# A change to a kernel

A Trainium2 kernel in raw Bass. Each change is traced through the code before it is run; then its result is given, and at the end why.

## The inputs

From the reference program:

~~~python
kernel_name = 'mk_flamingo_gated_d2_seqx_r4_555cb6'
~~~

The reference program's inputs, by name, type and shape:

~~~text
x: float32 [1, 2048, 256]
ctx_768: float32 [1, 1601, 192]
g_xattn: float32 [2]
g_ffn: float32 [2]
L0_xattn_Wq: float32 [256, 256]
L0_xattn_bq: float32 [256]
L0_xattn_Wkv: float32 [512, 192]
L0_xattn_bkv: float32 [512]
L0_xattn_Wo: float32 [256, 256]
L0_xattn_bo: float32 [256]
L0_ffn_gate_w: float32 [8, 256]
L0_ffn_shared_gate: float32 [512, 256]
L0_ffn_shared_up: float32 [512, 256]
L0_ffn_shared_down: float32 [256, 512]
L0_ffn_r_gate: float32 [8, 512, 256]
L0_ffn_r_up: float32 [8, 512, 256]
L0_ffn_r_down: float32 [8, 256, 512]
L1_xattn_Wq: float32 [256, 256]
L1_xattn_bq: float32 [256]
L1_xattn_Wk: float32 [192, 256]
L1_xattn_bk: float32 [256]
L1_xattn_Wv: float32 [192, 256]
L1_xattn_bv: float32 [256]
L1_xattn_W1: float32 [256, 512]
L1_xattn_b1: float32 [512]
L1_xattn_W2: float32 [512, 256]
L1_xattn_b2: float32 [256]
L1_ffn_Wg: float32 [256, 8]
L1_ffn_bg: float32 [8]
L1_ffn_W1: float32 [8, 256, 512]
L1_ffn_b1: float32 [8, 512]
L1_ffn_W2: float32 [8, 512, 256]
L1_ffn_b2: float32 [8, 256]
L1_ffn_gamma: float32 [256]
L1_ffn_beta: float32 [256]
~~~

## The kernel

This version passes the check below. Parts that the changes do not touch are left out, as marked.

~~~python
from contextlib import ExitStack
import concourse.bass as bass
from concourse import mybir
F32 = mybir.dt.float32
BF16 = mybir.dt.bfloat16
I32 = mybir.dt.int32
U32 = mybir.dt.uint32
ALU = mybir.AluOpType
ACT = mybir.ActivationFunctionType
AX = mybir.AxisListType
P = 128
S, D = 2048, 256
M, C = 1601, 192
# ... lines 14 to 20 stand in the diff
NC = -(-M // P)
MP = NC * P
CH = C // 2
QB = 512
NB = S // QB
TB = QB // P
HG = 4
NG = H // HG
KB = MP // 4
# ... lines 30 to 32 left out
SHIFT = 3
STEPS = NG * NC * 2
# ... lines 35 to 40 stand in the diff
SAFE = 40.0
KSLOT = [0, 1, 2, 0, 1, 0]
QSLOT = [0, 1, 2, 1, 2, 2]
RUNS = [(0, 0, 0, 3), (3, 0, 1, 2), (5, 0, 2, 1)]
NL = 2 * (S // P) // 4
class Layer:
    def __init__(self, n):
# ... lines 48 to 50 left out
        self.slots = self.top * NT
        self.tiles = self.slots + E - 1
        self.tiles += 1 - self.tiles % 2
        self.experts = E + (n == 0)
def build(nc, a, out):
    ctx = ExitStack()
    with ctx:
        def sb(name, shape, dt=F32):
            return ctx.enter_context(nc.sbuf_tensor(name, shape, dt))
        layers = [Layer(0), Layer(1)]
# ... lines 61 to 74 stand in the diff
        ones = sb("ones", [P, P])
        head_sum = sb("head_sum", [P, H])
# ... lines 77 to 80 left out
        tops = sb("tops", [1, 4])
        unsafe = sb("unsafe", [P, 1], I32)
        iota8 = sb("iota8", [P, E])
        iota_tile = sb("iota_tile", [P, 48])
# ... lines 85 to 106 left out
        work = sb("work", [P, 5632])
        def view(region, at, shape, dt=F32):
            n = 1
            for s in shape:
                n *= s
            words = n if dt != BF16 else n // 2
            v = region[:, at:at + words]
            if dt != F32:
                v = v.bitcast(dt)
            if len(shape) == 2:
                v = v.rearrange("p (a b) -> p a b", b=shape[1])
            elif len(shape) == 3:
                v = v.rearrange("p (a b c) -> p a b c", b=shape[1], c=shape[2])
            return v, at + words
        q2, at = view(arena, 0, [H, QB], BF16)
        k2, at = view(arena, at, [H, MP], BF16)
        v_aug, at = view(arena, at, [NC, H, VW])
        PROBS = at
        probs, at = [None] * RING, PROBS
# ... lines 126 to 129 left out
        at = PROBS
# ... lines 131 to 136 left out
        at = 0
# ... lines 138 to 140 left out
        rest, at = view(work, at, [KD, QB])
        squares, at = view(work, at, [2, KD, QB], BF16)
        at = 0
# ... lines 144 to 147 left out
        pv_sb, at = view(work, at, [QB])
        sums, at = view(work, at, [QB])
        o_norm, at = view(work, at, [2, QB])
        oT, at = view(work, at, [KD, QB])
        hidT, at = view(work, at, [4, QB])
        y_tmp, at = view(work, at, [2 * D])
        G = KD * F
        g_shared, at = view(arena, 0, [KD, F])
        u_shared, at = view(arena, at, [KD, F])
        d_shared, at = view(arena, at, [4, D])
        w_gate, w_up, w_down, at = [None] * 2, None, None, 3 * G
        w_gate[0], at = view(arena, at, [E, KD, F])
        w_up, at = view(arena, at, [E, KD, F])
# ... lines 161 to 163 left out
        eb2, at = view(arena, at, [E, D])
        sh_hT, at = view(arena, PROBS, [4, QB])
        sh_act, at = view(arena, at, [2, QB])
# ... lines 167 to 172 stand in the diff
        rxT = [[halves(t) for t in (hidT[:, 0:KD, :], hidT[:, KD:2 * KD, :], w1[:, :, :],
# ... lines 174 to 187 stand in the diff
            rows_out[i], at = view(work, at, [D])
        for i in range(2):
            w_now[i][0], _ = view(arena, i * G, [KD, F])
        w_now[0][1], _ = view(arena, 2 * G, [KD, F])
        w_now[1][1], at = view(work, at, [KD, F])
        at = 2 * KD * QB
# ... lines 194 to 200 left out
        rest1, _ = view(work, KD * QB, [KD, KB])
        TS = 2 * NT
        lg = sb("lg", [P, NT, E])
        mx = sb("mx", [P, NT, 8])
        ix = sb("ix", [P, NT, 8], U32)
        ixf = sb("ixf", [P, NT, 8])
        wts = sb("wts", [P, 3, NT])
        oh = sb("oh", [P, TS, E])
        tot = sb("tot", [P, TS, E])
        scan = [view(work, i * TS * E, [TS, E])[0] for i in range(2)]
        ends = [sb(f"ends{i}", [P, E]) for i in range(2)]
# ... lines 212 to 218 stand in the diff
        ps = ctx.enter_context(nc.psum_tensor("ps", [P, 8, 512], F32))
        sems = {}
        def sem(name):
            if name not in sems:
                sems[name] = nc.alloc_semaphore(name)
            return sems[name]
# ... lines 225 to 243 left out
        s_zero, s_set, s_pads = keep("zero_set"), keep("consts_set"), keep("context_padded")
# ... lines 245 to 271 left out
        def load_k2(eng, l, g, done):
            rows = k_img[l].rearrange("j d h s -> (j d) h s")
            for i, kj, _, n in RUNS:
                eng.dma_start(k2[i * DH:(i + n) * DH, HG * g:HG * g + HG, :],
                              rows[kj * DH:(kj + n) * DH, HG * g:HG * g + HG, :]).then_inc(done, 16)
# ... lines 277 to 298 left out
        def spread_ones(eng, done, n=1):
            eng.wait_ge(s_kones, 2 * n)
# ... lines 301 to 308 stand in the diff
            nc.vector.memset(ones[:, :], 1.0).then_inc(s_set, 1)
            for l in range(2):
                nc.vector.memset(norms[l][:, :], 0.0).then_inc(s_set, 1)
        def consts_pool(pool):
            chain = Chain(pool, "const_chain")
            chain(nc.gpsimd.memset(ident[:, :], 0.0))
            nc.gpsimd.affine_select(out=ident[:, :], in_=ident[:, :], compare_op=ALU.not_equal, fill=1.0,
                                    base=0, pattern=[[-1, P]], channel_multiplier=1).then_inc(s_id, 1)
            chain(nc.gpsimd.memset(below[:, :], 0.0))
            nc.gpsimd.affine_select(out=below[:, :], in_=below[:, :], compare_op=ALU.is_ge, fill=1.0,
# ... lines 319 to 328 stand in the diff
        def norm_rows(step, src, dst, n=TB):
            for t in range(n):
# ... lines 331 to 335 left out
            step(nc.vector.tensor_scalar(var_e[:, 0:n], mv[:, 0:n, 1], EPS, None, ALU.add))
# ... lines 337 to 350 left out
        def layer(L):
            l = L.n
            NTL, T = L.tiles, L.slots
            s_w, s_xn, s_rs, s_m1p = sem(f"attn_weights{l}"), sem(f"xn{l}"), sem(f"rest{l}"), sem(f"mid_parts{l}")
            s_xt, s_xtc = sem(f"xn_transposed{l}"), sem(f"xnT_copied{l}")
            s_pr, s_hi, s_sp = sem(f"projected{l}"), sem(f"high_parts{l}"), sem(f"split{l}")
            s_po = [sem(f"parts_stored{l}_{i}") for i in range(PARTS)]
# ... lines 358 to 360 left out
            s_k2, s_q2 = [sem(f"k2_in{l}_{g}") for g in range(NG)], [sem(f"q2_in{l}_{g}") for g in range(NG)]
            s_ctx = [sem(f"ctx_in{l}_{i}") for i in range(2)]
# ... lines 363 to 368 left out
            def load_q2(eng, at, g, done=None):
                cols = bass.ds(at, QB)
                rows = q_img[l].rearrange("r d h s -> (r d) h s")
# ... lines 372 to 377 left out
            with nc.Block() as block:
                @block.sync
                def _(sp):
# ... lines 381 to 387 left out
                    if l == 0:
# ... lines 389 to 404 left out
                        sp.wait_ge(s_zero, 1)
                        for i in range(2):
                            sp.dma_start(shift_dram[i].rearrange("r h s -> (r h) s").rearrange("a (n s) -> a n s", n=4),
                                         zero[0:SHIFT * H, 0:D].bitcast(BF16).unsqueeze(1)
                                         .broadcast_to([SHIFT * H, 4, 2 * D])).then_inc(s_sz, 16)
# ... lines 410 to 434 left out
                    sp.wait_ge(s_w, 16 * (5 if L.mlp else 3))
                @block.scalar
                def _(act):
# ... lines 438 to 487 left out
                def _(pe):
# ... lines 489 to 560 left out
                    if l == 0:
                        pe.wait_ge(s_xtc, NB)
# ... lines 563 to 572 left out
                def _(dve):
# ... lines 574 to 580 left out
                    def item(n):
# ... lines 582 to 596 left out
                        nc.vector.tensor_tensor(part[i][2][:, :, 0:w], rest[:, :, 0:w], part[i][1][:, :, 0:w],
                                                ALU.subtract).then_inc(s_sp, 1)
# ... lines 599 to 629 left out
                def _(pool):
# ... lines 631 to 637 left out
            s_m1, s_m2, s_m3 = [sem(f"max_part{l}_{i}") for i in range(3)]
# ... lines 639 to 646 left out
            with nc.Block() as block:
# ... lines 648 to 650 left out
                def _(sp):
# ... lines 652 to 677 left out
                def _(pe):
                    with asked(pe):
                        keys_in(pe, [0])
                        pe.wait_ge(s_ku, 48 * (NG - 1))
                        def head(h, first):
                            pe.wait_ge(s_hq, 48 if first else h * 48 + 48)
                            for t in range(NT):
                                bank = 4 * (t % 2)
                                if t >= 2:
                                    pe.wait_ge(s_mm, t - 1 if first else h * NT + t - 1)
# ... lines 688 to 693 left out
                            pe.wait_ge(s_mm, NT if first else h * NT + NT)
                            nc.tensor.transpose(ps[0:NT, 0, 0:P], top_neg, ident[:, :]).then_inc(s_mt, 1)
                            pe.wait_ge(s_mc, 1 if first else h + 1)
# ... lines 697 to 700 left out
                def _(dve):
                    with asked(dve):
                        def head(h, first):
                            for t in range(NT):
                                dve.wait_ge(s_ms, t + 1 if first else h * NT + t + 1)
                                nc.vector.tensor_reduce(top_neg[:, t:t + 1], ps[:, 4 * (t % 2):4 * (t % 2) + 4, 0:MW],
                                                        AX.XY, ALU.max, negate=True).then_inc(s_mm, 1)
                            dve.wait_ge(s_mt, 1 if first else h + 1)
                            nc.vector.tensor_copy(max_full, ps[0:NT, 0, 0:P]).then_inc(s_mc, 1)
                            dve.wait_ge(s_mc, 1 if first else h + 1)
# ... lines 711 to 713 left out
                            dve.wait_ge(s_m1, 1 if first else h + 1)
                            nc.vector.tensor_tensor(max_rest, max_full, max_parts[0], ALU.subtract).then_inc(s_m2, 1)
                            dve.wait_ge(s_m2, 1 if first else h + 1)
                            nc.vector.tensor_copy(max_parts[1], max_rest).then_inc(s_m3, 1)
                            dve.wait_ge(s_m3, 1 if first else h + 1)
                            nc.vector.tensor_tensor(max_parts[2], max_rest, max_parts[1], ALU.subtract
                                                    ).then_inc(s_mo, 1)
                        head(0, True)
                        with dve.Fori(1, H) as h:
# ... lines 723 to 738 stand in the diff
                                            sem(f"k1_squared{l}"), sem(f"k1_summed{l}"))
            s_kr, s_km, s_kl, s_kd = (sem(f"k1_rest{l}"), sem(f"k1_mid{l}"), sem(f"k1_low{l}"),
                                      [sem(f"k1_parts_out{l}_{i}") for i in range(2)])
            NO = 2 + (4 if L.mlp else 0)
# ... lines 743 to 756 left out
            with nc.Block() as block:
                @block.tensor
                def _(pe):
# ... lines 760 to 823 left out
                    def turn(b, k, out):
# ... lines 825 to 835 left out
                    def route(b, w):
                        if w == 30:
                            pe.wait_ge(s_u, b * NG + 2)
                            pe.wait_ge(s_ends, b)
                            turn(b - 1, 0, ps[:, 7, :]).then_inc(s_full7, 1)
                        elif w == 32:
                            pe.wait_ge(s_read7, use(b, NO))
                            turn(b - 1, 1, ps[:, 7, :]).then_inc(s_full7, 1)
# ... lines 844 to 858 left out
                    def last_turn():
                        pe.wait_ge(s_ends, NB)
                        pe.wait_ge(s_u, NB * NG - 1)
                        for k in range(KD):
                            last = turn(NB - 1, k, ps[:, 5 + k, :])
                        last.then_inc(s_rt, 1)
                    def last_logits():
                        pe.wait_ge(s_rc, KD)
                        logits(NB - 1, ps[:, 5, :]).then_inc(s_lg, 1)
                    def counts():
                        pe.wait_ge(s_oh, NB)
# ... lines 870 to 875 stand in the diff
                            pe.wait_ge(s_hm, n - 1)
# ... lines 877 to 881 left out
                    def shared_down(b):
                        if b == 0:
                            pe.wait_ge(s_read7, use(NB, NO - 1))
# ... lines 885 to 902 left out
                    if l == 1:
                        for w in range(NC + 1):
                            tail(NB, w)
# ... lines 906 to 911 stand in the diff
                            shared_up(0, f)
                        tail(NB, 10)
                        tail(NB, 11)
                        shared_up(0, 3)
                        tail(NB, 12)
                        tail(NB, 13)
# ... lines 918 to 927 left out
                        counts()
                        shared_up(2, 2)
                        shared_up(2, 3)
                        shared_up(3, 0)
# ... lines 932 to 937 stand in the diff
                        k_item(0)
# ... lines 939 to 943 left out
                def _(act):
                    for b in range(NB):
# ... lines 946 to 955 left out
                    def last_turn():
                        act.wait_ge(s_rt, 1)
                        for k in range(KD):
                            nc.scalar.activation(rxT[l][NB - 1][k], ps[:, 5 + k, :], ACT.Copy).then_inc(s_rc, 1)
# ... lines 960 to 979 left out
                    def k_item(n):
                        for ko in range(KD):
                            act.wait_ge(s_kp, n * KD + ko + 1)
                            if n >= 2 and ko == 0:
                                act.wait_ge(s_kl, n - 1)
                                act.wait_ge(s_kd[n % 2], 48)
# ... lines 986 to 991 left out
                    if l == 1:
                        last_turn()
                        act.wait_ge(s_mx, NB)
                        nc.scalar.activation(wts[:, 0, :], wts[:, 2, :], ACT.Exp).then_inc(s_ex, 1)
                    else:
# ... lines 997 to 1006 left out
                        act.wait_ge(s_mx, NB)
                        nc.scalar.activation(wts[:, 0, :], mx[:, :, 0], ACT.Exp, scale=-1.0).then_inc(s_ex, 1)
# ... lines 1009 to 1016 left out
                def _(dve):
# ... lines 1018 to 1021 left out
                    def group(b, g):
# ... lines 1023 to 1032 left out
                        nc.vector.tensor_tensor(o_norm[:, g % 2, :], pv_sb, sums, ALU.mult).then_inc(s_on, 1)
                        dve.drain()
                    def tail(b, now, first_group=None):
                        group(now, NG - 1)
                        k = 0
                        if L.mlp:
                            for f in range(4):
                                dve.wait_ge(s_full7, use(b, k))
                                nc.vector.tensor_scalar(hidT[:, f, :], ps[:, 7, :], b1[:, f:f + 1], 0.0,
                                                        ALU.add, ALU.max).then_inc(s_read7, 1)
                                k += 1
                        for pair in range(2):
                            dve.wait_ge(s_full7, use(b, k))
                            nc.vector.tensor_tensor(y_tmp.rearrange("p (t d) -> p t d", d=D),
                                                    ps[:, 7, :].rearrange("p (t d) -> p t d", d=D), b2[:, :, :],
                                                    ALU.add).then_inc(s_read7, 1)
                            dve.wait_ge(s_read7, use(b, k))
                            rows = x[:, now * TB + 2 * pair:now * TB + 2 * pair + 2, :]
                            nc.vector.scalar_tensor_tensor(out=rows, in0=y_tmp.rearrange("p (t d) -> p t d", d=D),
                                                           scalar=tg, in1=rows, op0=ALU.mult,
                                                           op1=ALU.add).then_inc(s_xup[pair], 1)
# ... lines 1054 to 1059 left out
                        norm_rows(step, tile(x), tile(xn)).then_inc(s_ends, 1)
# ... lines 1061 to 1064 left out
                    def route(b):
                        ts = range(b * TB, (b + 1) * TB)
                        rows = slice(b * TB, (b + 1) * TB)
# ... lines 1068 to 1074 left out
                        else:
                            last = nc.vector.tensor_tensor(lg[:, rows, :], got_logits,
                                                           rb[:, :].unsqueeze(1).broadcast_to([P, TB, E]), ALU.add)
                        if b < NB - 1:
# ... lines 1079 to 1083 left out
                        for t in ts:
# ... lines 1085 to 1091 stand in the diff
                            for t in ts:
                                last = nc.vector.tensor_scalar(oh[:, k * NT + t, :], iota8[:, :], ixf[:, t, k:k + 1],
                                                               None, ALU.is_equal)
                                if k == 0 and t == ts[0]:
                                    last.then_inc(s_mx, 1)
                        last.then_inc(s_oh, 1)
                    dve.wait_ge(s_rw, 16 * (1 + l))
                    for b in range(NB):
# ... lines 1100 to 1110 left out
                    dve.wait_ge(s_ex, 1)
# ... lines 1112 to 1115 left out
                    else:
                        for t in range(NT):
                            last = nc.vector.tensor_scalar(xn[:, t, :], xn[:, t, :], wts[:, 2, t:t + 1], None, ALU.mult)
                        last.then_inc(s_xs, 1)
                    dve.wait_ge(s_cnt, 1)
# ... lines 1121 to 1137 left out
                    while step_ < E:
                        nc.vector.tensor_copy(ends[1 - j][:, 0:step_], ends[j][:, 0:step_])
                        chain(nc.vector.tensor_tensor(ends[1 - j][:, step_:E], ends[j][:, step_:E],
                                                      ends[j][:, 0:E - step_], ALU.add))
                        j, step_ = 1 - j, 2 * step_
                    end = ends[j]
                    chain(nc.vector.tensor_tensor(padc[:, 1, :], end[:, :], padc[:, 0, :], ALU.subtract))
                    chain(nc.vector.tensor_tensor(other[:, 0:T, :], incl[:, 0:T, :], tot[:, 0:T, :], ALU.subtract))
                    chain(nc.vector.tensor_tensor(incl[:, 0:T, :], before, other[:, 0:T, :], ALU.add))
                    chain(nc.vector.tensor_tensor(other[:, 0:T, :], incl[:, 0:T, :],
# ... lines 1148 to 1160 stand in the diff
                        if f == 0:
# ... lines 1162 to 1168 stand in the diff
                            for t in range(TB):
                                n = TB * b + t
                                dve.wait_ge(s_sd, n + 1)
# ... lines 1172 to 1177 stand in the diff
                                                    ).then_inc(s_kr, 1)
                            dve.wait_ge(s_kr, n + 1)
                            nc.vector.tensor_copy(part1[n % 2][1], rest1).then_inc(s_km, 1)
                            dve.wait_ge(s_km, n + 1)
                            nc.vector.tensor_tensor(part1[n % 2][2], rest1, part1[n % 2][1], ALU.subtract
# ... lines 1183 to 1189 left out
                def _(sp):
# ... lines 1191 to 1206 left out
                    for i in range(PARTS):
                        sp.wait_ge(s_po[i], stored(i, len(items)))
# ... lines 1209 to 1217 stand in the diff
                        for g in range(NG):
                            sp.wait_ge(s_qk, b * STEPS + 2 * NC * (g + 1))
                            if b < NB - 1:
                                load_q2(sp, (b + 1) * QB, g)
                            else:
# ... lines 1223 to 1228 stand in the diff
                        for e in range(E):
                            load_gate(sp, e)
                        for e in range(E):
                            load_up(sp, e)
                        for e in range(DOWN_KEPT):
                            load_down(sp, e)
# ... lines 1235 to 1240 stand in the diff
                            load_down(sp, e)
                        for n in range(4):
                            sp.wait_ge(s_kl, n + 1)
                            store_parts(sp, k_img[1], part1[n % 2], slice(n * KB, (n + 1) * KB), False, s_kd[n % 2])
# ... lines 1245 to 1248 left out
                    else:
                        for e in range(E):
                            load_down(sp, e)
                            load_biases(sp, e)
# ... lines 1253 to 1261 stand in the diff
                        for b in range(GP):
                            for f in range(4):
                                n = 4 * b + f
                                pool.wait_ge(s_sa, n + 1)
                                nc.gpsimd.tensor_tensor(sh_hT[:, f, :], sh_hT[:, f, :], sh_act[:, n % 2, :], ALU.mult
                                                        ).then_inc(s_hm, 1)
                            for t in range(TB):
                                n = TB * b + t
# ... lines 1270 to 1308 stand in the diff
                            sp.dma_start(got[k][:, b * TB:(b + 1) * TB, :],
                                         y_tok[l][k * S + b * QB:k * S + (b + 1) * QB, :]
                                         .rearrange("(t p) d -> p t d", p=P)).then_inc(s_back[b], 16)
                    if l == 0:
                        spread_ones(sp, s_kin[1], 2)
                        for i in range(2):
                            sp.wait_ge(s_kd[i], 96)
                        load_k2(sp, 1, 0, s_kin[1])
                    else:
# ... lines 1318 to 1321 left out
                        sp.wait_ge(s_o, 16 * NB)
                @block.tensor
                def _(pe):
                    number = {}
                    def expert(i):
                        if i not in number:
# ... lines 1328 to 1337 stand in the diff
                        if i >= 2:
                            pe.wait_ge(s_h, i - 1)
# ... lines 1340 to 1373 left out
                def _(act):
# ... lines 1375 to 1402 left out
                def _(dve):
                    def copy_rows(i):
# ... lines 1405 to 1423 stand in the diff
                            if i >= 2:
                                dve.wait_ge(s_dn, i - 1)
                            nc.vector.tensor_tensor(hT[i % 2], act_g[i % 2], ps[:, 3 + 2 * (i % 2), :]
                                                    .rearrange("p (f n) -> p f n", n=P), ALU.mult).then_inc(s_h, 1)
                        else:
                            e = dve.value_load(tile_e[0:1, i:i + 1], min_val=0, max_val=E - 1)
# ... lines 1430 to 1432 left out
                            nc.vector.tensor_tensor(act_g[i % 2], ps[:, 2 + 2 * (i % 2), :]
                                                    .rearrange("p (f n) -> p f n", n=P),
                                                    eb1[:, bass.ds(e, 1), :].rearrange("p a f -> p (a f)").unsqueeze(2)
                                                    .broadcast_to([P, 4, P]), ALU.add).then_inc(s_ga, 1)
# ... lines 1437 to 1443 left out
                    def finish(i):
# ... lines 1445 to 1447 left out
                        if i >= 2:
                            dve.wait_ge(s_st[i % 2], 16 * (i // 2))
                        if l == 0:
                            nc.vector.tensor_copy(rows_out[i % 2], ps[:, 6 + i % 2, 0:D]).then_inc(s_y, 1)
                        else:
                            nc.vector.tensor_tensor(rows_out[i % 2], ps[:, 6 + i % 2, 0:D],
                                                    eb2[:, bass.ds(e, 1), :].rearrange("p a n -> p (a n)"), ALU.add
                                                    ).then_inc(s_y, 1)
# ... lines 1456 to 1474 stand in the diff
                    finish(NTL - 1)
                    tg = tgate[:, 2 + l:3 + l]
                    chain = Chain(dve, f"back_chain{l}")
                    if l == 1:
                        nc.vector.tensor_scalar(gamma, gamma, tg, None, ALU.mult)
                        chain(nc.vector.tensor_scalar(beta, beta, tg, None, ALU.mult))
                    for b in range(NB):
                        ts = slice(b * TB, (b + 1) * TB)
                        dve.wait_ge(s_back[b], 16 * L.top)
# ... lines 1484 to 1495 left out
                        for t in range(b * TB, (b + 1) * TB):
                            last = nc.vector.scalar_tensor_tensor(out=got[0][:, t, :], in0=got[1][:, t, :],
                                                                  scalar=wts[:, 1, t:t + 1], in1=xn[:, t, :],
                                                                  op0=ALU.mult, op1=ALU.add)
                        chain(last)
                        chain(norm_rows(chain, lambda t: got[0][:, b * TB + t, :], lambda t: got[0][:, b * TB + t, :]))
                        gb = gamma.unsqueeze(1).broadcast_to([P, TB, D])
                        bb = beta.unsqueeze(1).broadcast_to([P, TB, D])
                        chain(nc.vector.tensor_tensor(got[0][:, ts, :], got[0][:, ts, :], gb, ALU.mult))
                        chain(nc.vector.tensor_tensor(x[:, ts, :], x[:, ts, :], bb, ALU.add))
# ... lines 1506 to 1518 stand in the diff
                        pad_v(Chain(pool, "v_pad_chain1"))
        for L in layers:
            layer(L)
            free_semaphores()
def layout(inputs, np):
# ... lines 1524 to 1529 left out
    turn = lambda w: flat(np.swapaxes(w.reshape(w.shape[:-1] + (H, DH)), -1, -2)).reshape(w.shape)
# ... lines 1531 to 1558 left out
~~~

## The check

Each version is built for the chip and then run in the instruction-level simulator with its race detector on. The run must end, and the outputs must be finite and agree with the reference within bounds. A version can fail by a data race, a semaphore race, a deadlock, NaN or inf, wrong values, a read of memory that it has not written, or a refusal by the build. The simulator fills memory that was never written with NaN and refuses most reads of bytes that still belong to an earlier tile.

## Change 1, to the kernel above

~~~diff
--- before.py
+++ after.py
@@ -14,7 +14,6 @@
 H, DH = 16, 16
 F, E = 512, 8
 EPS = 1e-5
-DX = D + 2
 SCALE = 1.0 / DH ** 0.5
 NT = S // P
 KD = D // P
@@ -35,6 +34,8 @@
 SB = 3
 PARTS = 3
 RING = 6
+ROWBUFS = 3
+PIECES = 4
 LAG = 2
 KC = KB // 4
 MW = (M - 1) // 4 + 1
@@ -61,14 +62,15 @@
         k_img = [nc.dram_tensor(f"k_img{l}", [3, DH, H, MP], BF16).ap() for l in range(2)]
         q_img = [nc.dram_tensor(f"q_img{l}", [3, DH, H, S], BF16).ap() for l in range(2)]
         shift_dram = [nc.dram_tensor(f"shift{l}", [SHIFT, H, S], BF16).ap() for l in range(2)]
-        list_x = [nc.dram_tensor(f"list_x{l.n}", [(l.tiles + 1) * P, DX], F32).ap() for l in layers]
+        xn_img = [nc.dram_tensor(f"xn_img{l.n}", [S, D], F32).ap() for l in layers]
         y_tok = [nc.dram_tensor(f"y_tok{l.n}", [3 * S + P, D], F32).ap() for l in layers]
         x = sb("x", [P, NT, D])
-        xt = sb("xt", [P, NT, DX])
-        xn = xt[:, :, 0:D]
-        zero = sb("zero", [P, DX])
-        dest_f = sb("dest_f", [P, 4])
-        dest = sb("dest", [P, 4], U32)
+        xn = sb("xn", [P, NT, D])
+        zero = sb("zero", [P, D])
+        code, pad = sb("code", [P, 48]), sb("pad", [P, 48])
+        dest, fetch = sb("dest", [P, 48], U32), sb("fetch", [P, 48], U32)
+        iota_row, iota_turn = sb("iota_row", [P, P]), sb("iota_turn", [P, 2 * NT])
+        own_row, pad_row = sb("own_row", [P, 1]), sb("pad_row", [P, 1])
         ctxT = sb("ctxT", [CH + 1, 2, MP])
         ident = sb("ident", [P, P])
         below = sb("below", [P, P])
@@ -167,6 +169,13 @@
         sh_y, at = view(arena, at, [2, D])
         squares1 = [view(arena, end_down, [KD, KB], BF16)[0],
                     view(w1[:, :, :].rearrange("p k n -> p (k n)"), 0, [KD, KB], BF16)[0]]
+        in_tile, in_row = [None] * 2, [None] * 2
+        token_in_tile = [None] * 2
+        for L in layers:
+            at = 2 * 2 * NT * E
+            in_tile[L.n], at = view(work, at, [L.slots, L.tiles + 1], BF16)
+            token_in_tile[L.n], at = view(work, at, [L.slots, 2 * (L.tiles + 1)], BF16)
+            in_row[L.n], at = view(work, at, [L.slots, P], BF16)
         got = [view(arena, i * PROBS, [NT, D])[0] for i in range(2)]
         flat = lambda t: t.rearrange("p a b -> p (a b)")
         halves = lambda t: [t[:, k, :] for k in range(KD)]
@@ -174,14 +183,15 @@
                                     flat(w2[:, :, :]).rearrange("p (k q) -> p k q", q=QB))],
                [[view(arena, PROBS + 4 * 2 * QB, [QB])[0], y_tmp]] * NB]
         at = 0
-        rows_in = [None] * 2
+        rows_in = [None] * ROWBUFS
         rowsT = [None] * 2
         act_g = [None] * 2
         hT = [None] * 2
         rows_out = [None] * 2
         w_now = [[None] * 2, [None] * 2]
+        for i in range(ROWBUFS):
+            rows_in[i], at = view(work, at, [D])
         for i in range(2):
-            rows_in[i], at = view(work, at, [DX])
             rowsT[i], at = view(work, at, [KD, P])
             act_g[i], at = view(work, at, [4, P])
             hT[i], at = view(work, at, [4, P])
@@ -212,7 +222,8 @@
         padc = sb("padc", [P, 2, E])
         padi = sb("padi", [P, 2, E], I32)
         slotf = sb("slotf", [P, TS])
-        slot = sb("slot", [P, TS], U32)
+        slot, rank = sb("slot", [P, TS], I32), sb("rank", [P, TS], I32)
+        rankf, startf = sb("rankf", [P, TS]), sb("startf", [P, TS])
         tilef = sb("tilef", [P, 48])
         tile_e = sb("tile_e", [P, 48], I32)
         gamma, beta = wqkv[:, 3, 0:D], wqkv[:, 3, D:2 * D]
@@ -301,8 +312,7 @@
             eng.dma_start(k2[ROWS:ROWS + SHIFT, 1:H, :],
                           k2[ROWS:ROWS + SHIFT, 0:1, :].broadcast_to([SHIFT, H - 1, MP])).then_inc(done, 16)
         def consts_dve():
-            nc.vector.memset(zero[:, D + 1:DX], 0.0)
-            nc.vector.memset(zero[:, 0:D], 0.0).then_inc(s_zero, 1)
+            nc.vector.memset(zero[:, :], 0.0).then_inc(s_zero, 1)
             nc.vector.memset(ctxT[0:CH, :, M:MP], 0.0)
             nc.vector.memset(ctxT[CH:CH + 1, 1, 0:M], 1.0)
             nc.vector.memset(ctxT[CH:CH + 1, 1, M:MP], 0.0).then_inc(s_pads, 1)
@@ -319,10 +329,13 @@
                                     base=0, pattern=[[-1, P]], channel_multiplier=1)
             nc.gpsimd.iota(iota8[:, :], pattern=[[1, E]], base=0, channel_multiplier=0,
                            allow_small_or_imprecise_dtypes=True)
-            nc.gpsimd.memset(xt[:, :, D + 1:DX], 0.0)
-            nc.gpsimd.iota(xt[:, :, D:D + 1].rearrange("p t a -> p (t a)"), pattern=[[P, NT]], base=0,
-                           channel_multiplier=1, allow_small_or_imprecise_dtypes=True)
-            nc.gpsimd.iota(zero[:, D:D + 1], pattern=[[0, 1]], base=2 * S, channel_multiplier=1,
+            nc.gpsimd.iota(iota_row[:, :], pattern=[[1, P]], base=0, channel_multiplier=0,
+                           allow_small_or_imprecise_dtypes=True)
+            nc.gpsimd.iota(iota_turn[:, :], pattern=[[1, 2 * NT]], base=1, channel_multiplier=0,
+                           allow_small_or_imprecise_dtypes=True)
+            nc.gpsimd.iota(own_row[:, :], pattern=[[0, 1]], base=0, channel_multiplier=1,
+                           allow_small_or_imprecise_dtypes=True)
+            nc.gpsimd.iota(pad_row[:, :], pattern=[[0, 1]], base=2 * S + P, channel_multiplier=1,
                            allow_small_or_imprecise_dtypes=True)
             nc.gpsimd.iota(iota_tile[:, :], pattern=[[P, 48]], base=0, channel_multiplier=0,
                            allow_small_or_imprecise_dtypes=True)
@@ -723,16 +736,16 @@
                             head(h, False)
             s_qk, s_exp, s_pv, s_u = sem(f"scores{l}"), sem(f"exps{l}"), sem(f"pv{l}"), sem(f"pv_copied{l}")
             s_copy, s_inv = sem(f"pv_saved{l}"), sem(f"sums_inverted{l}")
-            s_fill, s_ends = sem(f"list_filled{l}"), sem(f"x_normed{l}")
+            s_ends, s_img = sem(f"x_normed{l}"), sem(f"rows_in_dram{l}")
             s_full7, s_read7 = sem(f"bank7_full{l}"), sem(f"bank7_read{l}")
             s_on, s_oc = sem(f"o_normed{l}"), [sem(f"oT_in{l}_{i}") for i in range(2)]
             s_xup = [sem(f"x_updated{l}_{i}") for i in range(2)]
             s_ln = sem(f"moe_params_in{l}")
             s_e, s_se = sem(f"experts_in{l}"), sem(f"shared_in{l}")
             s_rt, s_rc, s_lg = sem(f"last_rows_turned{l}"), sem(f"last_rows_copied{l}"), sem(f"last_logits{l}")
-            s_oh, s_cnt, s_slot = sem(f"onehot{l}"), sem(f"counts{l}"), sem(f"slots{l}")
-            s_mx, s_ex, s_send, s_xs = (sem(f"tops{l}"), sem(f"top_exp{l}"), sem(f"rows_sent{l}"),
-                                        sem(f"rows_scaled{l}"))
+            s_oh, s_cnt, s_tok = sem(f"onehot{l}"), sem(f"counts{l}"), sem(f"tokens_in_tiles{l}")
+            s_row, s_list = sem(f"tokens_in_rows{l}"), sem(f"lists{l}")
+            s_mx, s_ex, s_xs = sem(f"tops{l}"), sem(f"top_exp{l}"), sem(f"rows_scaled{l}")
             s_sg, s_sa, s_hm, s_sd, s_sy, s_sx = (sem(f"shared_up{l}"), sem(f"shared_act{l}"), sem(f"shared_hidden{l}"),
                                                   sem(f"shared_down{l}"), sem(f"shared_out{l}"), sem(f"shared_added{l}"))
             s_kp, s_kf, s_kh, s_ks, s_kn = (sem(f"k1_projected{l}"), sem(f"k1_full{l}"), sem(f"k1_high{l}"),
@@ -870,6 +883,14 @@
                         nc.tensor.matmul(ps[:, 5, 0:T * E], below[:, :], oh[:, 0:T, :], start=True, stop=True)
                         nc.tensor.matmul(ps[:, 6, 0:T * E], ones[:, :], oh[:, 0:T, :], start=True, stop=True
                                          ).then_inc(s_cnt, 1)
+                    def lists():
+                        pe.wait_ge(s_tok, 1)
+                        for i in range(T):
+                            if i % (T // PIECES) == 0:
+                                pe.wait_ge(s_row, i // (T // PIECES) + 1)
+                            last = nc.tensor.matmul(ps[:, 6, 0:2 * (NTL + 1)], in_row[l][:, i, :],
+                                                    token_in_tile[l][:, i, :], start=(i == 0), stop=(i == T - 1))
+                        last.then_inc(s_list, 1)
                     def shared_up(b, f):
                         n = 4 * b + f
                         if n >= 2:
@@ -906,6 +927,7 @@
                         last_turn()
                         last_logits()
                         counts()
+                        lists()
                     else:
                         pe.wait_ge(s_se, 48)
                         for f in range(3):
@@ -932,6 +954,7 @@
                         shared_down(2)
                         for f in range(1, 4):
                             shared_up(3, f)
+                        lists()
                         shared_down(3)
                         pe.wait_ge(s_sy, NT)
                         pe.wait_ge(s_wk[1], 48)
@@ -1085,7 +1108,6 @@
                             last = nc.vector.max_index(ix[:, t, :], mx[:, t, :], lg[:, t, :])
                         step(last)
                         if l == 1:
-                            nc.vector.tensor_copy(xt[:, rows, D + 1], ix[:, rows, 0])
                             nc.vector.tensor_tensor(wts[:, 2, rows], mx[:, rows, 1], mx[:, rows, 0], ALU.subtract)
                         step(nc.vector.tensor_copy(ixf[:, rows, :], ix[:, rows, :]))
                         for k in range(L.top):
@@ -1148,13 +1170,41 @@
                                                   padc[:, 1, :].unsqueeze(1).broadcast_to([P, T, E]), ALU.add))
                     chain(nc.vector.tensor_tensor(incl[:, 0:T, :], other[:, 0:T, :], oh[:, 0:T, :], ALU.mult))
                     chain(nc.vector.tensor_reduce(slotf[:, 0:T], incl[:, 0:T, :], AX.X, ALU.add))
-                    nc.vector.tensor_copy(slot[:, 0:T], slotf[:, 0:T]).then_inc(s_slot, 1)
-                    chain(nc.vector.memset(tilef[:, :], 0.0))
-                    tv = tilef[:, 0:NTL]
-                    for e in range(E - 1):
-                        chain(nc.vector.scalar_tensor_tensor(out=tv, in0=iota_tile[:, 0:NTL], scalar=end[:, e:e + 1],
-                                                             in1=tv, op0=ALU.is_ge, op1=ALU.add))
-                    chain(nc.vector.tensor_copy(tile_e[:, :], tilef[:, :]))
+                    chain(nc.vector.tensor_copy(slot[:, 0:T], slotf[:, 0:T]))
+                    chain(nc.vector.tensor_scalar(rank[:, 0:T], slot[:, 0:T], P - 1, None, ALU.bitwise_and))
+                    chain(nc.vector.tensor_copy(rankf[:, 0:T], rank[:, 0:T]))
+                    chain(nc.vector.tensor_tensor(startf[:, 0:T], slotf[:, 0:T], rankf[:, 0:T], ALU.subtract))
+                    chain(nc.vector.tensor_tensor(in_tile[l], iota_tile[:, 0:NTL + 1].unsqueeze(1)
+                                                  .broadcast_to([P, T, NTL + 1]),
+                                                  startf[:, 0:T].unsqueeze(2).broadcast_to([P, T, NTL + 1]),
+                                                  ALU.is_equal))
+                    nc.vector.tensor_tensor(token_in_tile[l][:, :, 0:NTL + 1], in_tile[l],
+                                            iota_turn[:, 0:T].unsqueeze(2).broadcast_to([P, T, NTL + 1]), ALU.mult)
+                    nc.vector.tensor_scalar(token_in_tile[l][:, :, NTL + 1:], in_tile[l], own_row[:, 0:1], None,
+                                            ALU.mult).then_inc(s_tok, 1)
+                    past = view(work, 0, [NTL, E - 1])[0]
+                    chain(nc.vector.tensor_tensor(past, iota_tile[:, 0:NTL].unsqueeze(2).broadcast_to([P, NTL, E - 1]),
+                                                  end[:, 0:E - 1].unsqueeze(1).broadcast_to([P, NTL, E - 1]),
+                                                  ALU.is_ge))
+                    chain(nc.vector.tensor_reduce(tilef[:, 0:NTL], past, AX.X, ALU.add))
+                    nc.vector.tensor_copy(tile_e[:, 0:NTL], tilef[:, 0:NTL])
+                    for i in range(PIECES):
+                        js = slice(i * T // PIECES, (i + 1) * T // PIECES)
+                        n = T // PIECES
+                        nc.vector.tensor_tensor(in_row[l][:, js, :], iota_row[:, :].unsqueeze(1).broadcast_to([P, n, P]),
+                                                rankf[:, js].unsqueeze(2).broadcast_to([P, n, P]), ALU.is_equal
+                                                ).then_inc(s_row, 1)
+                    def places():
+                        dve.wait_ge(s_list, 1)
+                        turn, row = ps[:, 6, 0:NTL], ps[:, 6, NTL + 1:2 * NTL + 1]
+                        chain(nc.vector.tensor_copy(pad[:, 0:NTL], row))
+                        chain(nc.vector.scalar_tensor_tensor(out=code[:, 0:NTL], in0=turn, scalar=float(P),
+                                                             in1=pad[:, 0:NTL], op0=ALU.mult, op1=ALU.add))
+                        chain(nc.vector.tensor_scalar(pad[:, 0:NTL], code[:, 0:NTL], 0.0, pad_row[:, 0:1],
+                                                      ALU.is_equal, ALU.mult))
+                        chain(nc.vector.scalar_tensor_tensor(out=dest[:, 0:NTL], in0=code[:, 0:NTL], scalar=float(-P),
+                                                             in1=pad[:, 0:NTL], op0=ALU.add, op1=ALU.add))
+                        nc.vector.tensor_scalar(fetch[:, 0:NTL], dest[:, 0:NTL], S - 1, None, ALU.bitwise_and)
                     def shared_hidden(b, f):
                         n = 4 * b + f
                         dve.wait_ge(s_sa, n + 1)
@@ -1162,7 +1212,9 @@
                             dve.wait_ge(s_sd, TB * b)
                         nc.vector.tensor_tensor(sh_hT[:, f, :], sh_act[:, n % 2, :], ps[:, 2 * (n % 2) + 1, :], ALU.mult
                                                 ).then_inc(s_hm, 1)
-                    if l == 0:
+                    if l == 1:
+                        places()
+                    else:
                         for b in range(GP, NB):
                             for f in range(4):
                                 shared_hidden(b, f)
@@ -1172,6 +1224,7 @@
                                 nc.vector.scalar_tensor_tensor(out=x[:, n, :], in0=ps[:, (7, 4)[n % 2], 0:D],
                                                                scalar=tgate[:, 2:3], in1=x[:, n, :], op0=ALU.mult,
                                                                op1=ALU.add).then_inc(s_sy, 1)
+                        places()
                         for n in range(4):
                             dve.wait_ge(s_kh, KD * (n + 1))
                             nc.vector.tensor_tensor(rest1, full1[n % 2], part1[n % 2][0], ALU.subtract
@@ -1209,9 +1262,9 @@
                     for g in range(1, NG):
                         load_q2(sp, 0, g)
                         load_k2(sp, l, g, s_k2[g])
-                    n = L.tiles + 1
-                    sp.dma_start(list_x[l].rearrange("(t p) d -> p t d", p=P),
-                                 zero[:, :].unsqueeze(1).broadcast_to([P, n, DX])).then_inc(s_fill, 16)
+                    def store_rows(b):
+                        sp.dma_start(xn_img[l][b * QB:(b + 1) * QB, :].rearrange("(t p) d -> p t d", p=P),
+                                     xn[:, b * TB:(b + 1) * TB, :]).then_inc(s_img, 16)
                     for b in range(NB):
                         if b:
                             gather_heads(b - 1, NG - 1)
@@ -1223,6 +1276,9 @@
                                 over_group(g)
                             if g < NG - 1:
                                 gather_heads(b, g)
+                            if l == 1 and b and g == 1:
+                                sp.wait_ge(s_ends, b)
+                                store_rows(b - 1)
                     gather_heads(NB - 1, NG - 1)
                     sp.wait_ge(s_pv, NB * NG * NC)
                     if l == 0:
@@ -1235,6 +1291,9 @@
                         load_wk(sp, 1)
                         load_wv(sp, 1)
                         load_wq(sp, 1)
+                        sp.wait_ge(s_xs, 1)
+                        for b in range(NB):
+                            store_rows(b)
                         sp.wait_ge(s_sd, NT)
                         sp.wait_ge(s_sx, TB * GP)
                         for e in range(DOWN_KEPT, E):
@@ -1253,9 +1312,11 @@
                         sp.dma_start(eb1[:, :, :].rearrange("p e f -> p (e f)"), a["eb1"]).then_inc(s_e, 16)
                         sp.dma_start(gamma, spread(a["gamma"], D)).then_inc(s_ln, 16)
                         sp.dma_start(beta, spread(a["beta"], D)).then_inc(s_ln, 16)
+                        sp.wait_ge(s_ends, NB)
+                        store_rows(NB - 1)
                         sp.wait_ge(s_ln, 32)
                         sp.wait_ge(s_e, 16 * (3 * E + 1))
-                    sp.wait_ge(s_fill, 16)
+                    sp.wait_ge(s_img, 16 * NB)
                 @block.gpsimd
                 def _(pool):
                     if l == 0:
@@ -1270,39 +1331,21 @@
                                 pool.wait_ge(s_sy, n + 1)
                                 nc.gpsimd.tensor_tensor(x[:, n, :], x[:, n, :], sh_y[:, n % 2, :], ALU.add
                                                         ).then_inc(s_sx, 1)
-                    pool.wait_ge(s_slot, 1)
-                    pool.wait_ge(s_fill, 16)
-                    if l == 0:
-                        pool.wait_ge(s_xs, 1)
-                    for i in range(T):
-                        nc.gpsimd.indirect_dma_start(
-                            out=list_x[l], out_offset=bass.IndirectOffsetOnAxis(ap=slot[:, i:i + 1], axis=0),
-                            in_=xt[:, i % NT, :], in_offset=None).then_inc(s_send, 16)
-                    pool.wait_ge(s_send, 16 * T)
-            s_ld = [sem(f"rows_in{l}_{i}") for i in range(2)]
+            s_ld = [sem(f"rows_in{l}_{i}") for i in range(ROWBUFS)]
             s_st = [sem(f"rows_out{l}_{i}") for i in range(2)]
             s_t, s_tc, s_gu, s_ga, s_h = (sem(f"tile_T{l}"), sem(f"tile_Tc{l}"), sem(f"tile_gu{l}"),
                                           sem(f"tile_act{l}"), sem(f"tile_h{l}"))
             s_dn, s_y = sem(f"tile_down{l}"), sem(f"tile_y{l}")
             s_wg, s_wu = sem(f"tile_gate_in{l}"), sem(f"tile_up_in{l}")
-            s_df, s_de = sem(f"tile_choice{l}"), sem(f"tile_dest{l}")
             s_back = [sem(f"rows_back{l}_{b}") for b in range(NB)]
             s_o, s_xf = sem(f"out{l}"), sem(f"x_final{l}")
             s_v, s_va = sem(f"next_v_projected{l}"), sem(f"next_v_copied{l}")
             with nc.Block() as block:
                 @block.sync
                 def _(sp):
-                    def load(i):
-                        if i >= 2:
-                            sp.wait_ge(s_t, i - 1)
-                            sp.wait_ge(s_de, i - 1)
-                        sp.dma_start(rows_in[i % 2], list_x[l][i * P:(i + 1) * P, :]).then_inc(s_ld[i % 2], 16)
-                    for i in range(NTL):
-                        load(i)
                     if l == 0:
                         sp.wait_ge(s_dn, NTL)
                     for i in range(2):
-                        sp.wait_ge(s_ld[i], 16 * (NTL // 2 + 1 - i))
                         sp.wait_ge(s_st[i], 16 * (NTL // 2 + 1 - i))
                     for b in range(NB):
                         for k in range(L.top):
@@ -1328,10 +1371,10 @@
                             number[i] = pe.value_load(tile_e[0:1, i:i + 1], min_val=0, max_val=E - 1)
                         return number[i]
                     def turn_rows(i):
-                        pe.wait_ge(s_ld[i % 2], 16 * (i // 2 + 1))
+                        pe.wait_ge(s_ld[i % ROWBUFS], 16 * (i // ROWBUFS + 1))
                         for k in range(KD):
                             last = nc.tensor.transpose(ps[:, i % 2, k * P:(k + 1) * P],
-                                                       rows_in[i % 2][:, k * P:(k + 1) * P], ident[:, :])
+                                                       rows_in[i % ROWBUFS][:, k * P:(k + 1) * P], ident[:, :])
                         last.then_inc(s_t, 1)
                     def up(i):
                         pe.wait_ge(s_tc, i + 1)
@@ -1405,19 +1448,6 @@
                         dve.wait_ge(s_t, i + 1)
                         nc.vector.tensor_copy(rowsT[i % 2], ps[:, i % 2, 0:D].rearrange("p (k n) -> p k n", n=P)
                                               ).then_inc(s_tc, 1)
-                    def place(i):
-                        j = i % 4
-                        if i >= 4:
-                            dve.wait_ge(s_st[i % 2], 16 * (i // 2 - 1))
-                        token, first = rows_in[i % 2][:, D:D + 1], rows_in[i % 2][:, D + 1:DX]
-                        if l == 0:
-                            nc.vector.tensor_copy(dest[:, j:j + 1], token).then_inc(s_de, 1)
-                        else:
-                            nc.vector.tensor_scalar(dest_f[:, j:j + 1], first, tilef[:, i:i + 1], float(S),
-                                                    ALU.not_equal, ALU.mult).then_inc(s_df, 1)
-                            dve.wait_ge(s_df, i + 1)
-                            nc.vector.tensor_tensor(dest[:, j:j + 1], dest_f[:, j:j + 1], token, ALU.add
-                                                    ).then_inc(s_de, 1)
                     def hidden(i):
                         if l == 0:
                             dve.wait_ge(s_ga, i + 1)
@@ -1456,19 +1486,17 @@
                     copy_rows(0)
                     if l == 0:
                         copy_up(0)
+                        for i in range(2):
+                            dve.wait_ge(s_kd[i], 96)
                         copy_up(1)
-                    place(0)
                     copy_rows(1)
                     hidden(0)
-                    place(1)
                     if l == 0:
                         copy_up(2)
                     for i in range(1, NTL):
                         if i + 1 < NTL:
                             copy_rows(i + 1)
                         hidden(i)
-                        if i + 1 < NTL:
-                            place(i + 1)
                         finish(i - 1)
                         if l == 0 and i + 2 < NTL:
                             copy_up(i + 2)
@@ -1506,13 +1534,23 @@
                         nc.vector.tensor_tensor(x[:, ts, :], x[:, ts, :], got[0][:, ts, :], ALU.add).then_inc(s_xf, 1)
                 @block.gpsimd
                 def _(pool):
+                    def fetch_rows(i):
+                        if i >= ROWBUFS:
+                            pool.wait_ge(s_t, i - ROWBUFS + 1)
+                        nc.gpsimd.indirect_dma_start(
+                            out=rows_in[i % ROWBUFS], out_offset=None, in_=xn_img[l],
+                            in_offset=bass.IndirectOffsetOnAxis(ap=fetch[:, i:i + 1], axis=0)
+                            ).then_inc(s_ld[i % ROWBUFS], 16)
+                    for i in range(ROWBUFS):
+                        fetch_rows(i)
                     for i in range(NTL):
-                        pool.wait_ge(s_de, i + 1)
+                        if i + ROWBUFS < NTL:
+                            fetch_rows(i + ROWBUFS)
                         pool.wait_ge(s_y, i + 1)
                         if i:
                             pool.wait_ge(s_st[(i - 1) % 2], 16 * ((i - 1) // 2 + 1))
                         nc.gpsimd.indirect_dma_start(
-                            out=y_tok[l], out_offset=bass.IndirectOffsetOnAxis(ap=dest[:, i % 4:i % 4 + 1], axis=0),
+                            out=y_tok[l], out_offset=bass.IndirectOffsetOnAxis(ap=dest[:, i:i + 1], axis=0),
                             in_=rows_out[i % 2], in_offset=None).then_inc(s_st[i % 2], 16)
                     if l == 0:
                         ones_row(pool, 2)
~~~

### Trace

1. Hunks in order.
- Constants: `DX` goes; `ROWBUFS = 3`, `PIECES = 4` come.
- Tensors: `list_x`, `xt`, `dest_f` go; `xn_img`, plain `xn`, `code`, `pad`, `dest`, `fetch`, iotas, `own_row`, `pad_row` come.
- Views: `in_tile`, `token_in_tile`, `in_row` in `work`; `rows_in` grows to three buffers of 256 words.
- `slot` becomes I32; `rank`, `rankf`, `startf` added.
- Constants on DVE and Pool: the `zero` memset and new iotas.
- Semaphores: `s_fill`, `s_slot`, `s_send`, `s_df`, `s_de` go; `s_img`, `s_tok`, `s_row`, `s_list` come.
- PE: `lists()` in bank 6. DVE: one-hot building and `places()`. SP: `store_rows`. Pool: `fetch_rows`. DVE in the last block: waits on `s_kd`.

2. Shapes. Layer 0 has one choice per token and layer 1 two, since the old `float(S)` offset serves two choices only in layer 1. Slots are 16 and 32; tiles 23 and 39, both odd, so no extra one. `2 * (NTL + 1)` is 48 and 80 columns, inside one 512-column bank. `iota_tile` has 48 entries, above 40.

3. Are the decoded numbers right? `lists` sums, over slots and partitions, `in_row` (rank one-hot) times `token_in_tile` (turn 1..32, then partition 0..127). Each list position has at most one token, so the sum is exact; all values are below 256 and exact in BF16. `code = turn*128 + p`. For slot i, `dest = code - 128 = i*128 + p`, which is `k*S + t*128 + p`, as the read-back of `y_tok` expects. An empty place has code 0: dest = -128 + 4096 + 128 + p = 4096 + p, inside 3S+P rows. `fetch = dest & 2047` gives the token row, or p for an empty place. The last real value, 31*128+127 = 4095, gives fetch 2047, inside `xn_img`. Closed.

4. Operands. `rank` is an AND on an I32 tensor and `fetch` on U32; the Trainium skill's page on DVE scalar operands says bit-vector ops pass raw bits and a raw immediate, so integer inputs are right. `code` reads one PSUM operand and one SBUF operand. The matmul takes BF16 with BF16. `past` reduces into F32. No operand is illegal.

5. Do the new views in `work` collide? The group `pv_sb`..`y_tmp` sums to 512+512+1024+1024+2048+512 = 5632, so it starts at 0. Layer 0: `in_tile` 512..704, `token_in_tile` 704..1088, `in_row` 1088..2112. Layer 1: 512..1152, 1152..2432, 2432..4480. `scan` ends at 512. These cover `sums`, `o_norm`, `oT` and, in layer 1, part of `hidT`. Attention users finish before the tail is evacuated by DVE, and the writes follow `s_cnt`, which follows all four routes. Layer 0 `rxT` starts at 3072 in `hidT`; layer 1's `rxT` uses arena and `y_tmp` at 5120. No overlap.

6. `past` at 0..273 overlays `scan`. The previous reader of `incl` is the chained reduce into `slotf`. `end` lives in its own tensor. Closed.

7. Layer 0 next users: `rest1` is 1024..1856, over `token_in_tile` and `in_row`. DVE writes it after `places()`, which does `dve.wait_ge(s_list, 1)`; PE has read everything by then. Whatever lies at 2048 belongs to the K parts; ACT's `k_item` waits `s_kp`, raised by matmuls issued after `lists()`, and TensorE matmuls complete in program order by the skill's TensorE page. Closed.

8. Order inside the lists. `s_tok` is on the second half's write, the same `last.then_inc` form as `s_xs`, on a strict FIFO queue; `in_tile` is chained. Pieces: T=16 gives n=4, PE waits `s_row` 1,2,3,4 at i=0,4,8,12; T=32 at 0,8,16,24. DVE writes slices of the same size. Correct.

9. Bank 6: `counts` puts totals there. DVE's reads of the counts precede the write that raises `s_tok`, so the `start` matmul cannot run early. In layer 0 the shared expert uses banks 0..3 and (7, 4). Could `k_item(0)` write bank 6 while `places()` reads it? PE enters it after `s_sy` reaches NT, and DVE starts `places()` just after that. The banks of `k_item` are in left-out lines; its wait on `s_sy` is for the evacuation of 7 and 4. Left as a residual risk.

10. Deadlock in layer 0? PE: `shared_up(3, 3)`, `lists()`, `shared_down(3)`. DVE makes `s_tok` and all `s_row` before its shared loop, needing only `s_cnt`. `shared_up(3,3)` needs `s_hm` 14, from DVE `shared_hidden(3,1)`, which needs `s_sd` 12 from `shared_down(2)`, before `lists`. `places()` comes after `s_sd` 16, itself after `lists`. No cycle.

11. `store_rows`. Layer 0: SP waits `s_xs`, raised before DVE waits `s_cnt`; four stores. Layer 1: b=1,2,3 at g=1 wait `s_ends` 1,2,3 and store 0,1,2; the last waits 4. The sum is 64, which `16 * NB` expects. At b, g=1, `s_ends` b needs the tail of b-1, whose last gather was issued at the top of the iteration. No cycle. `xn` rows are final there: scaling is in layer 0 and precedes `s_xs`. The last block reads DRAM after this wait and the block boundary.

12. Unincremented last writes: `fetch` and `tile_e` rest on the block boundary. `iota8`, likewise without an increment, is read by DVE in later blocks. That mechanism is not printed, but nothing printed contradicts it.

13. Last block offsets: `rows_in` 0..768, `rowsT[0]` ..1024, `act_g[0]` ..1536, `hT[0]` ..2048, `rows_out[0]` ..2304, `rowsT[1]` ..2560, ..., `rows_out[1]` ..3840, `w_now[1][1]` ..4864, below 5632. Could K-part stores still read `work`? Those views start at `2 * KD * QB` = 2048. DVE waits both `s_kd` at 96 (two stores of 48 each) before `copy_up(1)`; only bytes below 2048 are touched earlier. `act_g[1]` follows `rowsT[1]`, which follows that wait. Closed.

14. Pool and PE. Fetches 0,1,2 run at once; fetch 3 waits `s_t` 1, fetch 22 waits 20. PE waits `s_ld[i % 3]` at 16, 16, 16, 32..., one DMA per semaphore in flight. Transposing tile i needs no scatter of tile i or later, so waiting `s_t` i+1 before scatter i cannot lock. Each scatter waits for the previous one, so repeated pad rows are ordered.

15. Removed blocks: waits on `s_de`, `s_df`, `s_fill`, `s_slot`, `s_send` leave with their producers; the SP `s_ld` wait is replaced by PE's. SBUF grows by about 1.6 KB; the total cannot be formed.

16. No printed line shows a fault. The riskiest new access is the reuse of `work` in the last block, closed by `dve.wait_ge(s_kd[i], 96)`; the remaining doubt is bank 6 against the unseen `k_item`. Forecast: a pass.

Verdict before the run: it passes the check (chance of passing: 82 in 100).

### Result

The version passed the check.

## Why change 1 passed

A near version failed with a data race:

~~~text
RaceCondition: Single-core race (core 0)
WRITE(work) without proper synchronization with prior op READ(work) that updates k1_parts_out0_1 to 80, but this WRITE only waited on k1_parts_out0_1 >= 48. The prior op is SDMA packets on HWDGE queue of SP (qSPDynamicHW) engines 0,1,2,3,4,5,6,7,8,9,10,11,12,13,14,15 (#240 on engine 0).
Prior Instruction I-8368 :  SP DMACopy out=[dt.bfloat16@k_img1_set+427232:[[1664, 128], [212992, 2], [1, 416]]] in=[dt.bfloat16@work_set+7424:[[11264, 128], [416, 2], [1, 416]]] queue=qSPDynamicHW mode=Copy oob_is_err=True cce_op=AluOpType.bypass single_packet=False ant_dge_precooked=True  update:S[k1_parts_out0_1]+=16
[cut]
~~~

From that version to this one:

~~~diff
--- before.py
+++ after.py
@@ -1487,4 +1487,6 @@
                     if l == 0:
                         copy_up(0)
+                        for i in range(2):
+                            dve.wait_ge(s_kd[i], 96)
                         copy_up(1)
                     copy_rows(1)
~~~

The easiest place to break was the reuse of `work` in layer 0's last block, and DVE's `dve.wait_ge(s_kd[i], 96)` keeps it right.

The near version lacks only that loop. Its message names an SP store that may still be reading `work` and brings `k1_parts_out0_1` to 80, while the write had waited only for 48. The store reads bf16 elements 7424 to 8255 of each `work` row, that is words 3712 to 4127. Its output offset, 427232 = 425984 + 3 × 416, makes it the middle part of the fourth K piece.

By the printed views `w_now[1][1]` occupies words 3840 to 4863, so the two overlap. The writer is cut from the message. It is likely `copy_up(1)`, whose body is left out, as the added loop stands directly before it.

Each parity stores twice, three DMAs of 16 each, so 96 means all have landed. The 48 matches ACT's older `act.wait_ge(s_kd[n % 2], 48)`.

Before the change, `load(i)` ran on SP's queue behind these stores, and `copy_rows(0)` followed its arrival. That likely gave the order, since the DMA page says a later descriptor's completion on one engine implies earlier reads are done. `fetch_rows` now runs on Pool's queue, which gives no such order.

Without that queue order, as the message shows, the write must wait for the store's own increment.

On a chip. No chip run of this version is shown, and a pass in the simulator leaves that open.

The trace in hindsight. The forecast was right. Step 13 decided it: it names the K-part stores, the overlap range and the `s_kd` wait, though the part views' exact extent and the body of `copy_up` are left out. Its "bytes below 2048" should read words: the printed views count fp32 words.

Step 10 is false in "needing only `s_cnt`": `dve.wait_ge(s_ex, 1)` stands earlier in the same DVE stream. The no-cycle finding stands: the run ended without a deadlock, and ACT's printed wait before its exponent is for `s_mx`, which the DVE raises before that; ACT's lines just before it are left out.

Step 9 left the banks of `k_item` open and step 12 the block boundary; both rested on unprinted lines. The pass settles both for the check. Step 15 did not ask what order the removed SP loads had given.

To carry over. When a load moves from one DMA queue to another, check which earlier DMAs on the old queue its arrival had shown to be finished, and whether a write over their source now waits for their own full semaphore count.
